# Rescheduling the tail of each graph pass: gather-layer and router steps split up, one late expert unit instead of two, layer-1 weight steps moved into the interleaved chain, router hidden layer moved to another buffer

A Trainium2 kernel in raw Bass, reviewed for correctness before it was run.

## The reference

~~~python
import numpy as np
import jax
import jax.numpy as jnp
def _softmax(x, axis=-1):
    return jax.nn.softmax(x, axis=axis)
def _gelu(x):
    return jax.nn.gelu(x, approximate=True)
def _silu(x):
    return jax.nn.silu(x)
def _sigmoid(x):
    return jax.nn.sigmoid(x)
def _layernorm(x, axis=-1, eps=1e-05):
    m = jnp.mean(x, axis=axis, keepdims=True)
    v = jnp.var(x, axis=axis, keepdims=True)
    return (x - m) / jnp.sqrt(v + eps)
def _scatter_add(tgt, idx, src, axis=0):
    return tgt.at[idx].add(src)
def _segment_sum(src, seg, n):
    return jax.ops.segment_sum(src, seg, n)
kernel_name = 'mk_adj_ffn_d2_adj_r2_0c82df'
def setup_inputs(seed: int=0):
    np.random.seed(seed)
    _w = jnp.asarray
    def _rec_inputs():
        import jax
        import jax.numpy as jnp
        _gk = jax.random.key(seed)
        x = -0.0005146 + 1 * jax.random.normal(jax.random.fold_in(_gk, 1), (8, 1024, 128), jnp.float32)
        _w = (1.0 + jnp.arange(1024, dtype=jnp.float32)) ** (-0.5)
        _w = _w / _w.mean()
        _pij = jnp.clip(0.00390625 * _w[:, None] * _w[None, :], 0.0, 1.0)
        _a = jax.random.uniform(jax.random.fold_in(_gk, 2), (8, 1024, 1024)) < _pij
        adj = _a.astype(jnp.int32)
        return (x, adj)
    x, adj = _rec_inputs()
    def _L0_gnn_setup():
        import jax, jax.numpy as jnp
        import numpy as np
        B, N, C, OUT, S = (4, 1024, 128, 128, 25)
        DENSITY = 0.008
        key = jax.random.key(seed)
        kA, kX, kW = jax.random.split(key, 3)
        A = jax.random.bernoulli(kA, DENSITY, (B, N, N)).astype(jnp.int32)
        X = jax.random.normal(kX, (B, N, C), dtype=jnp.float32)
        W = jax.random.normal(kW, (2 * C, OUT), dtype=jnp.float32) * np.float32(1.0 / np.sqrt(2 * C))
        b = jnp.zeros((OUT,), dtype=jnp.float32)
        return {'A': A, 'X': X, 'W': W, 'b': b}
    _L0_gnn_all = _L0_gnn_setup()
    _L0_gnn_in = {k: v for k, v in _L0_gnn_all.items() if k in ('W', 'b')}
    del _L0_gnn_all
    def _L0_ffn_setup():
        import jax, jax.numpy as jnp
        import numpy as np
        TOP_K = 2
        key = jax.random.key(seed)
        ks = jax.random.split(key, 4)
        B, L, D, H, E = (8, 2048, 128, 512, 8)
        s = 0.02
        return {'x': jax.random.normal(ks[0], (B, L, D), jnp.float32), 'Wg': jax.random.normal(ks[1], (D, E), jnp.float32) * s, 'bg': jnp.zeros((E,), jnp.float32), 'W1': jax.random.normal(ks[2], (E, D, H), jnp.float32) * s, 'b1': jnp.zeros((E, H), jnp.float32), 'W2': jax.random.normal(ks[3], (E, H, D), jnp.float32) * s, 'b2': jnp.zeros((E, D), jnp.float32)}
    _L0_ffn_all = _L0_ffn_setup()
    _L0_ffn_in = {k: v for k, v in _L0_ffn_all.items() if k in ('Wg', 'bg', 'W1', 'b1', 'W2', 'b2')}
    del _L0_ffn_all
    def _L1_gnn_setup():
        import jax, jax.numpy as jnp
        import numpy as np
        UNITS = 128
        NUM_HEADS = 8
        HEAD_DIM = UNITS // NUM_HEADS
        B, N = (8, 1024)
        key = jax.random.key(seed)
        ks = jax.random.split(key, 7)
        node_features = jax.random.normal(ks[0], (B, N, UNITS), dtype=jnp.float32)
        adjacency_matrix = jax.random.randint(ks[1], (B, N, N), 0, 2, dtype=jnp.int32)
        s = 1.0 / np.sqrt(UNITS)
        Wq = jax.random.normal(ks[2], (UNITS, UNITS), dtype=jnp.float32) * s
        Wk = jax.random.normal(ks[3], (UNITS, UNITS), dtype=jnp.float32) * s
        Wv = jax.random.normal(ks[4], (UNITS, UNITS), dtype=jnp.float32) * s
        Wo = jax.random.normal(ks[5], (UNITS, UNITS), dtype=jnp.float32) * s
        bo = jnp.zeros((UNITS,), dtype=jnp.float32)
        return {'node_features': node_features, 'adjacency_matrix': adjacency_matrix, 'Wq': Wq, 'Wk': Wk, 'Wv': Wv, 'Wo': Wo, 'bo': bo}
    _L1_gnn_all = _L1_gnn_setup()
    _L1_gnn_in = {k: v for k, v in _L1_gnn_all.items() if k in ('Wq', 'Wk', 'Wv', 'Wo', 'bo')}
    del _L1_gnn_all
    def _L1_ffn_setup():
        import jax, jax.numpy as jnp
        import numpy as np
        E, D, H, TOP_K = (6, 128, 128, 2)
        ROUTER_H = D // 2
        key = jax.random.key(seed)
        ks = jax.random.split(key, 12)
        s = 1.0 / np.sqrt(D)
        sh = 1.0 / np.sqrt(H)
        sr = 1.0 / np.sqrt(ROUTER_H)
        return {'features': jax.random.normal(ks[0], (8, 2048, D), dtype=jnp.float32), 'router_w1': jax.random.uniform(ks[1], (D, ROUTER_H), jnp.float32, -s, s), 'router_b1': jnp.zeros((ROUTER_H,), jnp.float32), 'router_w2': jax.random.uniform(ks[2], (ROUTER_H, E), jnp.float32, -sr, sr), 'router_b2': jnp.zeros((E,), jnp.float32), 'expert_w1': jax.random.uniform(ks[3], (E, D, H), jnp.float32, -s, s), 'expert_b1': jnp.zeros((E, H), jnp.float32), 'expert_w2': jax.random.uniform(ks[4], (E, H, H), jnp.float32, -sh, sh), 'expert_b2': jnp.zeros((E, H), jnp.float32), 'expert_w3': jax.random.uniform(ks[5], (E, H, D), jnp.float32, -sh, sh), 'expert_b3': jnp.zeros((E, D), jnp.float32)}
    _L1_ffn_all = _L1_ffn_setup()
    _L1_ffn_in = {k: v for k, v in _L1_ffn_all.items() if k in ('router_w1', 'router_b1', 'router_w2', 'router_b2', 'expert_w1', 'expert_b1', 'expert_w2', 'expert_b2', 'expert_w3', 'expert_b3')}
    del _L1_ffn_all
    return {'x': x, 'adj': adj, 'L0_gnn_W': _L0_gnn_in['W'], 'L0_gnn_b': _L0_gnn_in['b'], 'L0_ffn_Wg': _L0_ffn_in['Wg'], 'L0_ffn_bg': _L0_ffn_in['bg'], 'L0_ffn_W1': _L0_ffn_in['W1'], 'L0_ffn_b1': _L0_ffn_in['b1'], 'L0_ffn_W2': _L0_ffn_in['W2'], 'L0_ffn_b2': _L0_ffn_in['b2'], 'L1_gnn_Wq': _L1_gnn_in['Wq'], 'L1_gnn_Wk': _L1_gnn_in['Wk'], 'L1_gnn_Wv': _L1_gnn_in['Wv'], 'L1_gnn_Wo': _L1_gnn_in['Wo'], 'L1_gnn_bo': _L1_gnn_in['bo'], 'L1_ffn_router_w1': _L1_ffn_in['router_w1'], 'L1_ffn_router_b1': _L1_ffn_in['router_b1'], 'L1_ffn_router_w2': _L1_ffn_in['router_w2'], 'L1_ffn_router_b2': _L1_ffn_in['router_b2'], 'L1_ffn_expert_w1': _L1_ffn_in['expert_w1'], 'L1_ffn_expert_b1': _L1_ffn_in['expert_b1'], 'L1_ffn_expert_w2': _L1_ffn_in['expert_w2'], 'L1_ffn_expert_b2': _L1_ffn_in['expert_b2'], 'L1_ffn_expert_w3': _L1_ffn_in['expert_w3'], 'L1_ffn_expert_b3': _L1_ffn_in['expert_b3']}
def reference(x, adj, L0_gnn_W, L0_gnn_b, L0_ffn_Wg, L0_ffn_bg, L0_ffn_W1, L0_ffn_b1, L0_ffn_W2, L0_ffn_b2, L1_gnn_Wq, L1_gnn_Wk, L1_gnn_Wv, L1_gnn_Wo, L1_gnn_bo, L1_ffn_router_w1, L1_ffn_router_b1, L1_ffn_router_w2, L1_ffn_router_b2, L1_ffn_expert_w1, L1_ffn_expert_b1, L1_ffn_expert_w2, L1_ffn_expert_b2, L1_ffn_expert_w3, L1_ffn_expert_b3):
    import jax
    import jax.numpy as jnp
    def _L0_gnn_ref(A, X, W, b):
        import jax, jax.numpy as jnp
        import numpy as np
        B, N, C, OUT, S = (4, 1024, 128, 128, 25)
        DENSITY = 0.008
        mask = A != 0
        neg_inf = jnp.float32(-jnp.inf)
        pri = -jnp.arange(N, dtype=jnp.float32)
        scores = jnp.where(mask, pri, neg_inf)
        vals, idx = jax.lax.top_k(scores, S)
        valid = vals > neg_inf
        feats = jax.vmap(lambda x, i: x[i])(X, idx)
        feats = jnp.where(valid[..., None], feats, neg_inf)
        agg = feats.max(axis=2)
        degree = mask.sum(axis=-1)
        agg = jnp.where((degree <= S)[..., None], jnp.maximum(agg, 0.0), agg)
        h = jnp.concatenate([X, agg], axis=-1)
        out = jax.nn.relu(jnp.einsum('bnf,fo->bno', h, W) + b)
        return out
    def _L0_ffn_ref(x, Wg, bg, W1, b1, W2, b2):
        import jax, jax.numpy as jnp
        import numpy as np
        TOP_K = 2
        B, L, D = x.shape
        E = W1.shape[0]
        xf = x.reshape(-1, D)
        gate_logits = xf @ Wg + bg
        top_w, top_i = jax.lax.top_k(gate_logits, TOP_K)
        top_w = jax.nn.softmax(top_w, axis=-1)
        w_dense = jnp.sum(jax.nn.one_hot(top_i, E, dtype=xf.dtype) * top_w[..., None], axis=1)
        out = jnp.zeros_like(xf)
        for e in range(E):
            h = jax.nn.gelu(xf @ W1[e] + b1[e], approximate=False)
            out = out + w_dense[:, e:e + 1] * (h @ W2[e] + b2[e])
        return out.reshape(B, L, D)
    def _L1_gnn_ref(node_features, adjacency_matrix, Wq, Wk, Wv, Wo, bo):
        import jax, jax.numpy as jnp
        import numpy as np
        UNITS = 128
        NUM_HEADS = 8
        HEAD_DIM = UNITS // NUM_HEADS
        B, N = (8, 1024)
        b, n, _ = node_features.shape
        h, d = (NUM_HEADS, HEAD_DIM)
        q = (node_features @ Wq).reshape(b, n, h, d).transpose(0, 2, 1, 3)
        k = (node_features @ Wk).reshape(b, n, h, d).transpose(0, 2, 1, 3)
        v = (node_features @ Wv).reshape(b, n, h, d).transpose(0, 2, 1, 3)
        scores = jnp.einsum('bhqd,bhkd->bhqk', q, k) / jnp.sqrt(jnp.float32(d))
        mask = adjacency_matrix[:, None, :, :] > 0
        scores = jnp.where(mask, scores, jnp.float32(-1000000000.0))
        w = jax.nn.softmax(scores, axis=-1)
        ctx = jnp.einsum('bhqk,bhkd->bhqd', w, v)
        ctx = ctx.transpose(0, 2, 1, 3).reshape(b, n, h * d)
        return ctx @ Wo + bo
    def _L1_ffn_ref(features, router_w1, router_b1, router_w2, router_b2, expert_w1, expert_b1, expert_w2, expert_b2, expert_w3, expert_b3):
        import jax, jax.numpy as jnp
        import numpy as np
        E, D, H, TOP_K = (6, 128, 128, 2)
        ROUTER_H = D // 2
        rh = jax.nn.relu(features @ router_w1 + router_b1)
        expert_logits = jax.nn.softmax(rh @ router_w2 + router_b2, axis=-1)
        top_w, top_i = jax.lax.top_k(expert_logits, TOP_K)
        routing_weights = jax.nn.softmax(top_w, axis=-1)
        h1 = jax.nn.relu(jnp.einsum('bsd,edh->bseh', features, expert_w1) + expert_b1)
        h2 = jax.nn.relu(jnp.einsum('bseh,ehf->bsef', h1, expert_w2) + expert_b2)
        expert_out = jnp.einsum('bsef,efo->bseo', h2, expert_w3) + expert_b3
        sel = jnp.take_along_axis(expert_out, top_i[:, :, :, None], axis=2)
        combined = jnp.sum(sel * routing_weights[..., None], axis=2)
        return combined
    x = x + _L0_gnn_ref(adj, _layernorm(x, axis=-1), L0_gnn_W, L0_gnn_b)
    x = x + _L0_ffn_ref(_layernorm(x, axis=-1), L0_ffn_Wg, L0_ffn_bg, L0_ffn_W1, L0_ffn_b1, L0_ffn_W2, L0_ffn_b2)
    x = x + _L1_gnn_ref(_layernorm(x, axis=-1), adj, L1_gnn_Wq, L1_gnn_Wk, L1_gnn_Wv, L1_gnn_Wo, L1_gnn_bo)
    x = x + _L1_ffn_ref(_layernorm(x, axis=-1), L1_ffn_router_w1, L1_ffn_router_b1, L1_ffn_router_w2, L1_ffn_router_b2, L1_ffn_expert_w1, L1_ffn_expert_b1, L1_ffn_expert_w2, L1_ffn_expert_b2, L1_ffn_expert_w3, L1_ffn_expert_b3)
    return x
_drawn_inputs = setup_inputs
def setup_inputs(seed=0):
    import zlib
    import numpy as np
    out = dict(_drawn_inputs(seed))
    spreads = {'L0_gnn_b': (0.0, 0.1),
     'L0_ffn_bg': (0.0, 0.1),
     'L0_ffn_b1': (0.0, 0.433),
     'L0_ffn_b2': (0.0, 0.1),
     'L1_gnn_bo': (0.0, 0.1),
     'L1_ffn_router_b1': (0.0, 0.1),
     'L1_ffn_router_b2': (0.0, 0.276),
     'L1_ffn_expert_b1': (0.0, 0.8),
     'L1_ffn_expert_b2': (0.0, 0.38),
     'L1_ffn_expert_b3': (0.0, 0.1)}
    factors = {}
    for name, (base, spread) in spreads.items():
        noise = np.random.default_rng([zlib.crc32(name.encode()), seed]).standard_normal(out[name].shape)
        drawn = base * np.exp(spread * noise) if base else spread * noise
        out[name] = jnp.asarray(drawn.astype(out[name].dtype))
    for name, factor in factors.items():
        out[name] = (out[name] * factor).astype(out[name].dtype)
    return out
~~~

## The kernel before

This version passed the check below.

Parts that the change does not touch are left out, as marked.

~~~python
from contextlib import ExitStack
import concourse.bass as bass
from concourse import mybir
F32 = mybir.dt.float32
BF16 = mybir.dt.bfloat16
F16 = mybir.dt.float16
U8 = mybir.dt.uint8
I32 = mybir.dt.int32
U32 = mybir.dt.uint32
ALU = mybir.AluOpType
ACT = mybir.ActivationFunctionType
AX = mybir.AxisListType
GRAPHS, NODES, C = 8, 1024, 128
P = 128
TILES = NODES // P
HALF = 512
HTILES = HALF // P
SLOTS = 25
TOP = 32
ROUNDS = TOP // 8
ROWS = NODES + 1
E0, HID0 = 8, 512
HC = HID0 // P
E1, RH = 6, 64
EP = 8
HEADS, D = 8, 16
PARTS = 3
PAIRS = 6
QPART = [0, 1, 0, 1, 2, 0]
KPART = [0, 0, 1, 1, 0, 2]
SROWS = PAIRS * D
GH = 4
BIG = float(2 ** 30)
LOWEST = -3.0e38
EPS = 1e-5
ORDER0 = [(hf, e) for hf in range(2) for e in range(E0)]
FINDS_EARLY = 13
ORDER1 = [(hf, e) for hf in range(2) for e in range(E1)]
CLASS_SLOTS = (8, 16)
UNITS_MIDDLE = 2
UNITS_LATE = 2
def spread(main, extra):
    s, done = [], 0
    for n, step in enumerate(main):
        s.append(step)
        upto = (n + 1) * len(extra) // len(main)
        s += extra[done:upto]
        done = upto
    return s + extra[done:]
def weave(scores, main, extra):
    s, tensor, vector, emptied = [], 0.0, 0.0, []
    scores, main, extra = list(scores), list(main), list(extra)
    every = (len([k for k in scores if k[0] == "s"]) * 1.35 + 30) / (len(extra) + 1)
    placed = 0
    while scores or main:
        if extra and tensor >= placed * every:
            placed += 1
            s.append(extra.pop(0))
            vector = max(vector, tensor) + {"find": 5.0 if s[-1][1:] != (0,) else 11.0, "pmax": 4.5}.get(s[-1][0], 0.0)
        elif scores and scores[0][0] != "s":
            if scores[0][0] == "mask":
                vector += 0.9
            s.append(scores.pop(0))
        elif scores and (len(emptied) < 2 or emptied[-2] <= tensor or not main):
            tensor = max(tensor, emptied[-2] if len(emptied) > 1 else 0.0) + 0.43
            vector = max(vector, tensor) + 1.3
            emptied.append(vector)
            s.append(scores.pop(0))
        else:
            if main[0][0] == "acc0":
                vector = max(vector, tensor) + 1.15
            else:
                tensor += 0.87
            s.append(main.pop(0))
    return s + extra
def schedule(att, unit, near, load):
    scores = []
    if att:
        for t in range(TILES):
            scores.append(("mask", t))
            if t + 1 < TILES:
                scores.append(("load_mask", t + 1))
            scores += [("s", t, h) for h in range(HEADS)]
    finds = []
    if near:
        finds += [("deg", 0), ("class", 0)]
        for t in range(TILES):
# ... lines 88 to 97 left out
    def experts0(mine):
        s = []
        for k in range(len(mine) + 1):
            if k < len(mine):
                s += [("up0", mine[k], c) for c in range(HC)]
            if k > 0:
                s += [("down0", mine[k - 1], tt) for tt in range(HTILES)] + [("acc0", mine[k - 1])]
        return s
    units = list(range(len(ORDER0))) if unit else []
    late = units[len(units) - UNITS_LATE:] if att and unit else []
    middle = units[len(units) - UNITS_LATE - UNITS_MIDDLE:-UNITS_LATE] if att and unit else []
    early = units[:len(units) - len(late) - len(middle)]
    groups = [(qh, g) for qh in range(2) for g in range(2)]
    second = []
    if att:
        second = [("mparts",), ("mT",)]
        for n, (qh, g) in enumerate(groups):
            for kc in range(TILES):
                second.append(("st", qh, g, kc))
                if kc == 1 and n > 0:
                    second.append(("fin", *groups[n - 1]))
                if kc == 3 and n == 2:
                    second.append(("proj", 0))
                if kc > 0:
# ... lines 122 to 124 left out
    main = experts0(early)
    if not att and not unit:
        s += finds
    elif not att:
        s += spread(main, finds)
    else:
        cut = FINDS_EARLY if finds else 0
        s += weave(scores, main, finds[:cut]) + second[:1] + experts0(middle[:1])
        s += second[1:2] + experts0(middle[1:])
        s += spread(second[2:], finds[cut:])
    late_up = [[("up0", k, c) for c in range(HC)] for k in late] + [[]] * 5
    late_down = [[("down0", k, tt) for tt in range(HTILES)] for k in late] + [[]] * 5
    late_acc = [[("acc0", k)] for k in late] + [[]] * 5
    if att:
        s += [("fin", 1, 1)] + late_up[0] + [("proj", 1), ("x2",), ("lnv", 3)]
    if near:
        s += [("pmax", TILES - 1)]
    s += late_down[0] + late_up[1]
    if att:
        s += [("ln", 3)]
    s += late_acc[0]
    if att:
        s += [("t1",)]
    s += late_down[1]
    for n in range(2, len(late)):
        s += late_up[n] + late_acc[n - 1]
        if n == 2:
            s += [("cha", 1)]
        s += late_down[n]
    if near:
        s += ([("bias",)] if not unit else [])
    if att and len(late) <= 2:
        s += [("cha", 1)]
    s += late_acc[max(1, len(late) - 1)]
    if unit:
        s += [("take",), ("lnv", 2)]
    if near:
        s += [("load_res",), ("gnn",)]
    if att:
        s += [("chb", 1)]
    if unit:
        s += [("ln", 2)]
    if att:
        s += [("chc", 1)]
    s += [("shift",)]
    chain = []
    if unit:
        chain += [("qT",)]
    if near:
        chain += [("gnn_add",), ("lnv", 1)]
    if unit:
        chain += [("qk", 0)]
    if near:
        chain += [("ln", 1)]
    if unit:
        chain += [("qk", 1)]
    if near:
        chain += [("t0",)]
    if unit:
        chain += [("v",), ("next_mask",)]
    if load:
        chain += [("load_x",)]
    if near:
        chain += [("cha", 0), ("chb", 0), ("chc", 0)]
    if load:
        chain += [("lnv", 0), ("ln", 0), ("store_x",), ("next_adj", 0), ("next_adj", 1)]
    experts1 = []
    if att:
        n1 = len(ORDER1)
        for k in range(n1 + 3):
            if k < n1:
                experts1.append(("u1", k))
            if 1 <= k <= n1:
# ... lines 198 to 200 left out
            if k >= 3:
                experts1.append(("acc1", k - 3))
    s += spread(experts1, chain) if experts1 else chain
    if att:
        s.append(("store",))
    if load and not near:
        s.append(("load_w",))
    return s
def signals(step):
    k = step[0]
    H = lambda *key: [("H", key, 1)]
    Y = lambda *key: [("Y", key, 1)]
    A = lambda *key: [("A", key, 1)]
    if k == "lnv":
        return [("var", ("ln", step[1]), 1), ("sq", ("ln", step[1]), 1)]
    if k == "ln":
        return [("xn0" if step[1] == 0 else "xn", step, 1)]
    if k == "gnn":
        return sum([H("xn", hf) + A("agg", hf) for hf in range(2)], []) + Y("gnn", 0) + Y("gnn", 1)
    if k == "gnn_add":
        return [("x1", step, 1)]
    if k == "take":
        return [("took", step, 1)]
    if k == "load_res":
        return [("resx", step, 16)]
    if k == "load_x":
        return [("xin", step, 16)]
    if k == "store_x":
        return [("tab", step, 16)]
    if k in ("load_adj", "next_adj"):
        return [(f"adj{step[1] % 2}", step, 16)]
# ... lines 232 to 240 left out
        return H(*step) + [("cat", step, 1)]
    if k == "pmax":
        return [(f"gat{step[1] % 2}", step, 16 * SLOTS), ("aggr", step, 1)]
    if k == "qT":
        return H("ta", 0) + H("ta", 1) + A("tq", 0) + A("tq", 1)
    if k == "qk":
        i = step[1]
        return (H("qk", i, 0) + H("qk", i, 1) + [("q1", ("q1", i, 0), 1), ("q1", ("q1", i, 1), 1),
                ("parts", step, 1), ("pd", step, 16), ("stack", step, 16 * PAIRS)])
    if k == "v":
        return H("v", 0) + H("v", 1)
    if k == "t0":
        return H("t0", 0) + H("t0", 1) + A("lg0")
    if k == "t1":
        return H("t1", 0) + H("t1", 1) + A("r1", 0) + A("r1", 1) + A("lg1")
    if k == "cha":
        return ([("dl", ("sm",), 1), ("ed", ("sm",), 1)] if step[1] == 1 else []) + [("dl", step, 1), ("ed", step, 1)]
    if k == "chb":
        return [("wts", step, 1), ("A", ("wT", step[1]), 1)]
    if k == "chc":
        return [("A", ("b", step[1], hf), 1) for hf in range(2)]
    if k == "up0":
        return H(*step)
    if k == "down0":
        return Y("y0", step[1]) if step[2] == HTILES - 1 else []
    if k == "s":
        return [("A", step, 1)]
# ... lines 268 to 273 left out
    if k == "av":
        return Y("av", step[1], step[2]) if step[3] == TILES - 1 else []
    if k == "fin":
        return H("ctx", step[1], step[2])
# ... lines 278 to 286 left out
BANKS = {"A": 2, "H": 2, "Y": 2}
class Pass:
    def __init__(self, before, att, unit, near, load):
        self.att, self.unit, self.near, self.load = att, unit, near, load
        self.steps = schedule(att, unit, near, load)
        self.start = dict(before)
        self.place, self.bank, ring = {}, {}, dict(before["ring"])
        count = {}
        for step in self.steps:
            for name, key, much in signals(step):
                if name in BANKS:
# ... lines 298 to 302 left out
                    self.place[name, key] = count[self.bank[key]]
                else:
                    count[name] = count.get(name, 0) + much
                    self.place[name, key] = count[name]
# ... lines 307 to 313 left out
def graph_kernel(nc, x, adj, gW, gb, Wg, bg, W1, b1, W2, b2, Wq, Wk, Wv, Wo, bo,
                 rw1, rb1, rw2, rb2, ew1, eb1, ew2, eb2, ew3, eb3, out):
    ctx = ExitStack()
    with ctx:
        def sb(name, shape, dt=F32):
            return ctx.enter_context(nc.sbuf_tensor(name, shape, dt))
        def sem(name):
            return ctx.enter_context(nc.semaphore(name))
        table = nc.dram_tensor("table", (ROWS, C), F32, kind="Internal").ap()
        parts_dram = nc.dram_tensor("parts_dram", (2, PARTS, P, NODES), BF16, kind="Internal").ap()
# ... lines 324 to 327 left out
        Wat_sb = sb("Wat_sb", [P, 4, C])
        rw1_sb = sb("rw1_sb", [P, RH])
        rw2_sb = sb("rw2_sb", [RH, E1])
        ew_sb = sb("ew_sb", [P, 3, E1, C])
        gb_b = sb("gb_b", [P, C])
        bo_b = sb("bo_b", [P, C])
        bg_b = sb("bg_b", [P, E0])
        rb2_b = sb("rb2_b", [P, E1])
        bias_T = sb("bias_T", [P, P])
        EB1, EB2, RB1 = E0 * HC, E0 * HC + E1, E0 * HC + 2 * E1
        bias_diag = sb("bias_diag", [2 * TILES * EP, HTILES, C])
        ident = sb("ident", [P, P])
# ... lines 340 to 359 left out
        G = sb("G", [P, 2, SLOTS, C])
# ... lines 361 to 364 left out
        XT = sb("XT", [P, NODES])
        XT2 = sb("XT2", [P, NODES])
        XB = sb("XB", [P, NODES])
# ... lines 368 to 384 left out
        WT = sb("WT", [2 * TILES * EP, P])
# ... lines 386 to 388 left out
        HB = sb("HB", [P, 2, HC, HALF])
# ... lines 390 to 392 left out
        QS = sb("QS", [P, HEADS, NODES], BF16)
        KS = sb("KS", [P, HEADS, NODES], BF16)
        VS = sb("VS", [P, TILES, HEADS * (D + 1) + 32 - (D + 1)])
        VH = VS[:, :, 0:HEADS * (D + 1)].rearrange("p t (h e) -> p t h e", e=D + 1)
        parts = sb("parts", [P, PARTS, NODES], BF16)
        junk = parts[:, 0, :]
        MX = sb("MX", [P, HEADS, TILES])
# ... lines 400 to 405 left out
        XF = mask[:, 0:2, :].rearrange("p a n -> p (a n)").bitcast(F32)
        XQ = HB[:, 1, 0:2, :].rearrange("p a (t c) -> p (a t) c", c=C)
        rest = tmp
        CT = tmp
        ctxn = xn[:, 0:HTILES, :]
        ring_banks = {
            "A": [ctx.enter_context(nc.psum_tensor(f"PA{i}", [P, NODES], F32)) for i in range(2)],
            "H": [ctx.enter_context(nc.psum_tensor(f"PH{i}", [P, HALF], F32)) for i in range(2)],
            "Y": [ctx.enter_context(nc.psum_tensor(f"PY{i}", [P, HALF], F32)) for i in range(2)],
# ... lines 415 to 423 left out
        S = {name: sem(words) for name, words in {
# ... lines 425 to 506 left out
        N_LOADS = 16 * (len(loads) + len(late_loads))
        N_CONST = 6
        @block.sync
        def _(sp):
            sp.wait_ge(s_const, N_CONST)
            sp.dma_start(table[NODES:ROWS, :], zrows).then_inc(S["out"], 16)
            def body(ps, turn, b):
                for step in ps.steps:
                    kind = step[0]
                    if kind == "load_x":
                        if ps.near:
                            sp.wait_ge(*is_taken(ps, turn, ("xn", 1)))
                        sp.dma_start(xn0[:, :, :], x_v[b + 3, :, :, :]).then_inc(S["xin"], 16)
                    elif kind == "load_w":
                        for dst, src in loads + late_loads:
                            sp.dma_start(dst, src).then_inc(s_w, 16)
                    elif kind == "load_res":
                        if ps.unit:
                            sp.wait_ge(*at(ps, turn, "took", ("take",)))
                        sp.dma_start(res_n[:, :, :], x_v[b + 2, :, :, :]).then_inc(S["resx"], 16)
                    elif kind == "store_x":
                        sp.wait_ge(*at(ps, turn, "xn0", ("ln", 0)))
                        sp.dma_start(table[0:NODES, :].rearrange("(t p) c -> p t c", p=P),
                                     xn0[:, :, :]).then_inc(S["tab"], 16)
# ... lines 531 to 562 left out
                    elif kind == "store":
                        sp.wait_ge(*is_taken(ps, turn, ("y1", len(ORDER1) - 1)))
                        sp.dma_start(out_v[b, :, :, :], res_f).then_inc(S["out"], 16)
            over_passes(sp, body)
# ... lines 567 to 615 left out
        def _(dve):
# ... lines 617 to 630 left out
            def norm(ps, turn, step):
# ... lines 632 to 636 left out
                if i == 2 and ps.att:
                    dve.wait_ge(*is_taken(ps, turn, ("t1", 1)))
                    held_by(dve, dve_pad)
                dve.wait_ge(*at(ps, turn, "sq", step))
# ... lines 641 to 644 left out
                if i == 2:
                    dve.drain()
                    for t in range(TILES):
                        ins = dve.tensor_scalar(XQ[:, t, :], xn[:, t, :], keeps[1][:, t:t + 1], None, ALU.mult)
                ins.then_inc(S["xn0" if i == 0 else "xn"], 1)
                dve.drain()
            def find(ps, turn, t):
# ... lines 652 to 655 left out
                which = dve.value_load(degree_class[0:1, t:t + 1], min_val=0, max_val=2)
                dve.wait_ge(*at(ps, turn, f"adj{t % 2}", ("load_adj", t) if t >= 2 else None))
                dve.scalar_tensor_tensor(out=score[:, :], in0=adj_sb[:, t % 2, :], scalar=0,
                                         in1=countdown[:, :], op0=ALU.not_equal,
# ... lines 660 to 674 left out
            def pool_max(ps, turn, t):
# ... lines 676 to 689 left out
                settle(dve.tensor_scalar(agg[:, t, :], agg[:, t, :], floor[:, t:t + 1], None,
                                         ALU.max).then_inc(S["aggr"], 1))
            def gnn_add(ps, turn):
                dve.wait_ge(*at(ps, turn, "resx", ("load_res",)))
                held_by(dve, dve_pad)
                for hf in range(2):
# ... lines 696 to 707 left out
            def two_best(ps, turn, step):
                layer = step[1]
                if layer == 0:
                    dve.wait_ge(*is_full(ps, turn, ("lg0",)))
                    ins = dve.tensor_tensor(lg[:, :, 0:E0],
                                            psum(ps, ("lg0",))[:, 0:TILES * E0].rearrange("p (t e) -> p t e", e=E0),
                                            bg_b[:, :].unsqueeze(1).to_broadcast([P, TILES, E0]), ALU.add)
                    ins.then_inc(*emptied(ps, ("lg0",)))
                    dve.drain()
                    values = lg
                else:
                    dve.wait_ge(*is_full(ps, turn, ("lg1",)))
                    ins = dve.tensor_tensor(lg[:, :, 0:E1],
                                            psum(ps, ("lg1",))[:, 0:TILES * E1].rearrange("p (t e) -> p t e", e=E1),
                                            rb2_b[:, :].unsqueeze(1).to_broadcast([P, TILES, E1]), ALU.add)
                    ins.then_inc(*emptied(ps, ("lg1",)))
                    dve.drain()
                    settle(dve.tensor_reduce(out=dlt[:, :], in_=lg[:, :, 0:E1], axis=AX.X, op=ALU.max))
# ... lines 726 to 817 left out
            def body(ps, turn, b):
                for step in ps.steps:
# ... lines 820 to 847 left out
                    elif kind == "x2":
                        settle(dve.tensor_copy(res_f, res_b[:, :, :]))
                    elif kind == "take":
                        settle(dve.tensor_copy(res_b[:, :, :], res_n[:, :, :]).then_inc(S["took"], 1))
                    elif kind == "qk":
                        split_parts(ps, turn, step[1])
                    elif kind == "mask":
                        t = step[1]
                        if t == TILES // 2:
                            dve.wait_ge(*at(ps, turn, "out"))
                            held_by(dve, dve_pad)
                        dve.wait_ge(*at(ps, turn, "adjm", ("load_mask", t) if t >= 1 else None))
                        settle(dve.tensor_scalar(mask[:, t, :], adjm[:, :], 0, drop[:, t:t + 1],
                                                 ALU.is_le, ALU.mult).then_inc(S["adjmf"], 1))
# ... lines 862 to 919 left out
        def _(act):
            def copy_out(dst, ps, turn, key):
                act.wait_ge(*is_full(ps, turn, key))
                act.activation(dst, psum(ps, key)[:, 0:HALF], ACT.Copy).then_inc(*emptied(ps, key))
            act.wait_ge(s_made, 1)
            def body(ps, turn, b):
                for step in ps.steps:
                    kind = step[0]
                    if kind == "deg":
                        t = step[1]
                        act.wait_ge(*at(ps, turn, f"adj{t % 2}", ("load_adj", t) if t >= 2 else None))
                        act.activation(edges[:, :], adj_sb[:, t % 2, :], ACT.Abs, accum_out=degree[:, :])
                        act.drain()
                        for i in range(2):
                            ins = act.activation(excess[:, i:i + 1], degree[:, :], ACT.Relu, bias=less[:, i:i + 1])
                        ins.then_inc(S["dg"], 1)
                    elif kind == "class":
                        t = step[1]
                        act.wait_ge(*is_full(ps, turn, step))
                        act.activation(above[:, :], psum(ps, step)[0:1, 0:2], ACT.Sign,
                                       accum_out=above_sum[:, :]).then_inc(*emptied(ps, step))
                        act.drain()
                        act.activation(degree_class[0:1, t:t + 1], above_sum[:, :], ACT.Copy).then_inc(S["cat"], 1)
                        act.drain()
                    elif kind == "lnv":
                        act.wait_ge(*at(ps, turn, "var", ("ln", step[1])))
                        act.activation(sq[:, :], sd[:, :], ACT.Sqrt).then_inc(S["sq"], 1)
                    elif kind == "gnn":
                        for hf in range(2):
                            copy_out(XT[:, half[hf]], ps, turn, ("xn", hf))
                            copy_out(XT2[:, half[hf]], ps, turn, ("agg", hf))
                    elif kind == "qT":
                        for hf in range(2):
                            copy_out(XB[:, half[hf]], ps, turn, ("ta", hf))
                        for hf in range(2):
                            copy_out(XT2[:, half[hf]], ps, turn, ("tq", hf))
                    elif kind == "qk":
                        i = step[1]
                        for hf in range(2):
                            key = ("qk", i, hf)
                            act.wait_ge(*is_full(ps, turn, key))
                            if i == 1 and hf == 0:
                                act.wait_ge(*at(ps, turn, "pd", ("qk", 0)))
                            act.activation(parts[:, 0, half[hf]], psum(ps, key)[:, :],
                                           ACT.Copy).then_inc(S["q1"], 1)
                    elif kind == "v":
                        for hf in range(2):
                            key = ("v", hf)
                            act.wait_ge(*is_full(ps, turn, key))
                            act.activation(VH[:, htiles[hf], :, 0:D],
                                                   psum(ps, key)[:, 0:HALF].rearrange("p (t h d) -> p t h d", h=HEADS, d=D),
                                                   ACT.Copy).then_inc(*emptied(ps, key))
                    elif kind == "t0":
                        for hf in range(2):
                            copy_out(XT[:, half[hf]], ps, turn, ("t0", hf))
                    elif kind == "cha":
                        if step[1] == 1:
                            act.wait_ge(*at(ps, turn, "dl", ("sm",)))
                            act.activation(ex[:, :, 0:E1], lg[:, :, 0:E1], ACT.Exp).then_inc(S["ed"], 1)
                        act.wait_ge(*at(ps, turn, "dl", step))
                        act.activation(ed[:, :], dlt[:, :], ACT.Exp).then_inc(S["ed"], 1)
                    elif kind == "up0":
# ... lines 982 to 984 left out
                        act.activation(HB[:, i % 2, c, :], psum(ps, step)[:, :], ACT.Gelu,
                                               bias=bias_T[:, e * HC + c:e * HC + c + 1]).then_inc(*emptied(ps, step))
                    elif kind == "st":
                        _, qh, g, kc = step
                        for pr in range(2):
                            key = (*step, pr)
                            act.wait_ge(*is_full(ps, turn, key))
                            act.activation(HB[:, kc % 2, 2 * pr:2 * pr + 2, :],
                                                   psum(ps, key)[:, :].rearrange("p (h q) -> p h q", h=2),
                                                   ACT.Exp, scale=float(D) ** -0.5).then_inc(*emptied(ps, key))
                    elif kind == "proj":
                        copy_out(XB[:, half[step[1]]], ps, turn, ("ctxT", step[1]))
                    elif kind == "t1":
                        for hf in range(2):
                            copy_out(XF[:, half[hf]], ps, turn, ("t1", hf))
                        for hf in range(2):
                            key = ("r1", hf)
                            act.wait_ge(*is_full(ps, turn, key))
                            act.activation(XT2[0:RH, half[hf]], psum(ps, key)[0:RH, 0:HALF], ACT.Relu,
                                                   bias=bias_T[0:RH, RB1:RB1 + 1]).then_inc(*emptied(ps, key))
                    elif kind in ("u1", "u2"):
                        j = step[1]
                        hf, e = ORDER1[j]
                        act.wait_ge(*is_full(ps, turn, step))
                        k, col = (0, EB1) if kind == "u1" else (2, EB2)
                        act.activation(HB[:, 0, k + j % 2, :], psum(ps, step)[:, :], ACT.Relu,
                                               bias=bias_T[:, col + e:col + e + 1]).then_inc(*emptied(ps, step))
            over_passes(act, body)
        @block.tensor
        def _(pe):
            def transposes(ps, turn, key, src, hf):
# ... lines 1016 to 1026 left out
            def body(ps, turn, b):
                for step in ps.steps:
                    kind = step[0]
                    if kind == "class":
                        pe.wait_ge(*at(ps, turn, "dg", ("deg", step[1])))
                        pe.wait_ge(*is_free(ps, turn, step))
                        pe.matmul(psum(ps, step)[0:1, 0:2], ones[:, :], excess[:, :],
                                  start=True, stop=True).then_inc(*filled(ps, step))
                    elif kind == "bias":
                        pe.wait_ge(s_w, N_LOADS)
                        pe.wait_ge(s_const, N_CONST)
                        pe.transpose(ring_banks["Y"][0][:, 0:P], bias_rows, ident[:, :]).then_inc(s_btp, 1)
                        pe.wait_ge(s_bt, 1)
                    elif kind == "gnn":
                        pe.wait_ge(*at(ps, turn, "xn0"))
                        pe.wait_ge(*at(ps, turn, "aggr", ("pmax", TILES - 1)))
                        for hf in range(2):
                            transposes(ps, turn, ("xn", hf), xn0, hf)
                            transposes(ps, turn, ("agg", hf), agg, hf)
                        for hf in range(2):
                            pe.wait_ge(*is_taken(ps, turn, ("xn", hf)))
                            pe.wait_ge(*is_taken(ps, turn, ("agg", hf)))
                            key = ("gnn", hf)
                            pe.wait_ge(*is_free(ps, turn, key))
                            for tt in range(HTILES):
                                t = hf * HTILES + tt
                                o = psum(ps, key)[:, tt * C:(tt + 1) * C]
                                pe.matmul(o, XT[:, t * P:(t + 1) * P], gW_sb[:, 0, :], start=True, stop=False)
                                ins = pe.matmul(o, XT2[:, t * P:(t + 1) * P], gW_sb[:, 1, :], start=False, stop=True)
                            ins.then_inc(*filled(ps, key))
                    elif kind == "qT":
                        pe.wait_ge(*at(ps, turn, "xn", ("ln", 2)))
                        for hf in range(2):
                            transposes(ps, turn, ("ta", hf), xn, hf)
                        for hf in range(2):
                            transposes(ps, turn, ("tq", hf), XQ, hf)
                    elif kind == "qk":
                        i = step[1]
                        src = (XT2, XB)[i]
                        for hf in range(2):
                            if i == 0:
                                pe.wait_ge(*is_taken(ps, turn, ("tq", hf)))
                            key = ("qk", i, hf)
                            pe.wait_ge(*is_free(ps, turn, key))
                            pe.matmul(psum(ps, key)[:, :], Wat_sb[:, i, :], src[:, half[hf]],
                                             start=True, stop=True).then_inc(*filled(ps, key))
                    elif kind == "v":
                        for hf in range(2):
                            rows_times(ps, turn, ("v", hf), XB, hf, Wat_sb[:, 2, :])
                    elif kind == "t0":
                        pe.wait_ge(*at(ps, turn, "xn", ("ln", 1)))
                        for hf in range(2):
                            transposes(ps, turn, ("t0", hf), xn, hf)
                        pe.wait_ge(*is_taken(ps, turn, ("t0", 0)))
                        pe.wait_ge(*is_taken(ps, turn, ("t0", 1)))
                        pe.wait_ge(*is_free(ps, turn, ("lg0",)))
                        for t in range(TILES):
                            ins = pe.matmul(psum(ps, ("lg0",))[:, t * E0:(t + 1) * E0], XT[:, t * P:(t + 1) * P],
                                            Wg_sb[:, :], start=True, stop=True)
                        ins.then_inc(*filled(ps, ("lg0",)))
                    elif kind == "chb":
                        layer = step[1]
                        pe.wait_ge(*at(ps, turn, "wts", step))
                        key = ("wT", layer)
                        pe.wait_ge(*is_free(ps, turn, key))
                        pe.transpose(psum(ps, key)[:, 0:P], wts[layer][:, :, :].rearrange("p t e -> p (t e)"),
                                     ident[:, :]).then_inc(*filled(ps, key))
                    elif kind == "chc":
                        layer = step[1]
                        pe.wait_ge(*is_taken(ps, turn, ("wT", layer)))
                        for hf in range(2):
# ... lines 1098 to 1100 left out
                            rows = slice(first_row, first_row + HTILES * EP)
                            pe.matmul(psum(ps, key)[:, 0:HALF], WT[rows, :],
                                      bias_diag[rows, :, :].rearrange("k t c -> k (t c)"),
                                      start=True, stop=True).then_inc(*filled(ps, key))
                    elif kind == "up0":
                        _, i, c = step
                        hf, e = ORDER0[i]
                        pe.wait_ge(*is_free(ps, turn, step))
                        pe.matmul(psum(ps, step)[:, :], W1_sb[:, e, c * P:(c + 1) * P], XT[:, half[hf]],
                                         start=True, stop=True).then_inc(*filled(ps, step))
                    elif kind == "down0":
# ... lines 1112 to 1124 left out
                    elif kind == "s":
# ... lines 1126 to 1129 left out
                        for hf in range(2):
                            ins = pe.matmul(psum(ps, step)[:, half[hf]], QS[0:SROWS, h, t * P:(t + 1) * P],
                                            KS[0:SROWS, h, half[hf]], start=True, stop=True)
                        ins.then_inc(*filled(ps, step))
                    elif kind == "mT":
# ... lines 1135 to 1142 left out
                    elif kind == "st":
# ... lines 1144 to 1146 left out
                        for pr in range(2):
                            key = (*step, pr)
                            pe.wait_ge(*is_free(ps, turn, key))
                            for hh in range(2):
                                h = g * GH + 2 * pr + hh
                                o = psum(ps, key)[:, half[hh]]
                                pe.matmul(o, KS[0:SROWS + PARTS, h, kc * P:(kc + 1) * P],
                                          QS[0:SROWS + PARTS, h, half[qh]], start=True, stop=False)
                                for qt in range(HTILES):
                                    ins = pe.matmul(o[:, qt * P:(qt + 1) * P],
# ... lines 1157 to 1179 left out
                        ins.then_inc(*filled(ps, key))
                    elif kind == "proj":
                        qh = step[1]
                        pe.wait_ge(*is_taken(ps, turn, ("ctx", qh, 0)))
                        pe.wait_ge(*is_taken(ps, turn, ("ctx", qh, 1)))
                        transposes(ps, turn, ("ctxT", qh), ctxn, 0)
                        pe.wait_ge(*is_taken(ps, turn, ("ctxT", qh)))
                        rows_times(ps, turn, ("proj", qh), XB, qh, Wat_sb[:, 3, :])
                    elif kind == "t1":
                        pe.wait_ge(*at(ps, turn, "xn", ("ln", 3)))
                        for hf in range(2):
                            transposes(ps, turn, ("t1", hf), xn, hf)
                        for hf in range(2):
                            pe.wait_ge(*is_taken(ps, turn, ("t1", hf)))
                            key = ("r1", hf)
                            pe.wait_ge(*is_free(ps, turn, key))
                            pe.matmul(psum(ps, key)[0:RH, 0:HALF], rw1_sb[:, :], XF[:, half[hf]],
                                             start=True, stop=True).then_inc(*filled(ps, key))
                        pe.wait_ge(*is_taken(ps, turn, ("r1", 0)))
                        pe.wait_ge(*is_taken(ps, turn, ("r1", 1)))
                        pe.wait_ge(*is_free(ps, turn, ("lg1",)))
                        for t in range(TILES):
                            ins = pe.matmul(psum(ps, ("lg1",))[:, t * E1:(t + 1) * E1], XT2[0:RH, t * P:(t + 1) * P],
                                            rw2_sb[:, :], start=True, stop=True)
                        ins.then_inc(*filled(ps, ("lg1",)))
                    elif kind == "u1":
                        hf, e = ORDER1[step[1]]
                        pe.wait_ge(*is_free(ps, turn, step))
                        pe.matmul(psum(ps, step)[:, :], ew_sb[:, 0, e, :], XF[:, half[hf]],
                                         start=True, stop=True).then_inc(*filled(ps, step))
                    elif kind == "u2":
                        j = step[1]
                        hf, e = ORDER1[j]
                        pe.wait_ge(*is_taken(ps, turn, ("u1", j)))
                        pe.wait_ge(*is_free(ps, turn, step))
# ... lines 1215 to 1227 left out
_INS = ['x', 'adj', 'L0_gnn_W', 'L0_gnn_b', 'L0_ffn_Wg', 'L0_ffn_bg', 'L0_ffn_W1', 'L0_ffn_b1', 'L0_ffn_W2',
# ... lines 1229 to 1231 left out
def kernel(**inputs):
# ... lines 1233 to 1237 left out
    for name in _INS:
        a = np.ascontiguousarray(inputs[name])
        arrays[f"in_{name}"] = a
        args.append(nc.dram_tensor(f"in_{name}", a.shape, mybir.dt.from_np(a.dtype), kind="ExternalInput").ap())
    out = nc.dram_tensor("out_x", (GRAPHS, NODES, C), F32, kind="ExternalOutput").ap()
# ... lines 1243 to 1246 left out
~~~

## The change

The change shortens the stretch between attention and the layer-1 experts, where the tensor engine waits on other engines. It splits `gnn`, `t1` and `t0` into separate transpose and matmul steps (`gT`/`gnn`, `t1`/`r1`/`lg1`, `t0`/`lg0`) so that other work can fill the waits. It puts the router's hidden layer in `XB`, so that `XT2` is free for the gather-layer transposes at the same time. `chb 1`, `lnv 2`, `chc 1`, `ln 2` and `shift` join the chain spread among the layer-1 expert steps, `gnn_add` moves ahead within it, and the placement of the late expert units and the finds is retuned.

~~~diff
--- before.py
+++ after.py
@@ -33,13 +33,13 @@
 BIG = float(2 ** 30)
 LOWEST = -3.0e38
 EPS = 1e-5
 ORDER0 = [(hf, e) for hf in range(2) for e in range(E0)]
-FINDS_EARLY = 13
+FINDS_EARLY = 10
 ORDER1 = [(hf, e) for hf in range(2) for e in range(E1)]
 CLASS_SLOTS = (8, 16)
 UNITS_MIDDLE = 2
-UNITS_LATE = 2
+UNITS_LATE = 1
 def spread(main, extra):
     s, done = [], 0
     for n, step in enumerate(main):
         s.append(step)
@@ -49,9 +49,9 @@
     return s + extra[done:]
 def weave(scores, main, extra):
     s, tensor, vector, emptied = [], 0.0, 0.0, []
     scores, main, extra = list(scores), list(main), list(extra)
-    every = (len([k for k in scores if k[0] == "s"]) * 1.35 + 30) / (len(extra) + 1)
+    every = (len([k for k in scores if k[0] == "s"]) * 1.35 + 15) / (len(extra) + 1)
     placed = 0
     while scores or main:
         if extra and tensor >= placed * every:
             placed += 1
@@ -144,35 +144,49 @@
         s += [("ln", 3)]
     s += late_acc[0]
     if att:
         s += [("t1",)]
-    s += late_down[1]
+    s += late_down[1][:2]
+    if att:
+        s += [("r1",)]
+    s += late_down[1][2:3]
+    if near and not unit:
+        s += [("bias",)]
+    if near:
+        s += [("gT",)]
+    if att:
+        s += [("lg1",)]
+    s += late_down[1][3:]
     for n in range(2, len(late)):
         s += late_up[n] + late_acc[n - 1]
         if n == 2:
             s += [("cha", 1)]
         s += late_down[n]
     if near:
-        s += ([("bias",)] if not unit else [])
+        s += [("gnn",)]
     if att and len(late) <= 2:
         s += [("cha", 1)]
     s += late_acc[max(1, len(late) - 1)]
     if unit:
-        s += [("take",), ("lnv", 2)]
+        s += [("take",)]
     if near:
-        s += [("load_res",), ("gnn",)]
+        s += [("load_res",)]
+    chain = []
     if att:
-        s += [("chb", 1)]
+        chain += [("chb", 1)]
     if unit:
-        s += [("ln", 2)]
+        chain += [("lnv", 2)]
+    if near:
+        chain += [("gnn_add",)]
     if att:
-        s += [("chc", 1)]
-    s += [("shift",)]
-    chain = []
+        chain += [("chc", 1)]
+    if unit:
+        chain += [("ln", 2)]
+    chain += [("shift",)]
     if unit:
         chain += [("qT",)]
     if near:
-        chain += [("gnn_add",), ("lnv", 1)]
+        chain += [("lnv", 1)]
     if unit:
         chain += [("qk", 0)]
     if near:
         chain += [("ln", 1)]
@@ -181,8 +195,10 @@
     if near:
         chain += [("t0",)]
     if unit:
         chain += [("v",), ("next_mask",)]
+    if near:
+        chain += [("lg0",)]
     if load:
         chain += [("load_x",)]
     if near:
         chain += [("cha", 0), ("chb", 0), ("chc", 0)]
@@ -214,10 +230,12 @@
     if k == "lnv":
         return [("var", ("ln", step[1]), 1), ("sq", ("ln", step[1]), 1)]
     if k == "ln":
         return [("xn0" if step[1] == 0 else "xn", step, 1)]
+    if k == "gT":
+        return sum([H("xn", hf) + A("agg", hf) for hf in range(2)], [])
     if k == "gnn":
-        return sum([H("xn", hf) + A("agg", hf) for hf in range(2)], []) + Y("gnn", 0) + Y("gnn", 1)
+        return Y("gnn", 0) + Y("gnn", 1)
     if k == "gnn_add":
         return [("x1", step, 1)]
     if k == "take":
         return [("took", step, 1)]
@@ -249,11 +267,15 @@
                 ("parts", step, 1), ("pd", step, 16), ("stack", step, 16 * PAIRS)])
     if k == "v":
         return H("v", 0) + H("v", 1)
     if k == "t0":
-        return H("t0", 0) + H("t0", 1) + A("lg0")
+        return H("t0", 0) + H("t0", 1)
     if k == "t1":
-        return H("t1", 0) + H("t1", 1) + A("r1", 0) + A("r1", 1) + A("lg1")
+        return H("t1", 0) + H("t1", 1)
+    if k == "r1":
+        return A("r1", 0) + A("r1", 1)
+    if k in ("lg0", "lg1"):
+        return A(k)
     if k == "cha":
         return ([("dl", ("sm",), 1), ("ed", ("sm",), 1)] if step[1] == 1 else []) + [("dl", step, 1), ("ed", step, 1)]
     if k == "chb":
         return [("wts", step, 1), ("A", ("wT", step[1]), 1)]
@@ -943,9 +965,9 @@
                         act.drain()
                     elif kind == "lnv":
                         act.wait_ge(*at(ps, turn, "var", ("ln", step[1])))
                         act.activation(sq[:, :], sd[:, :], ACT.Sqrt).then_inc(S["sq"], 1)
-                    elif kind == "gnn":
+                    elif kind == "gT":
                         for hf in range(2):
                             copy_out(XT[:, half[hf]], ps, turn, ("xn", hf))
                             copy_out(XT2[:, half[hf]], ps, turn, ("agg", hf))
                     elif kind == "qT":
@@ -996,12 +1018,13 @@
                         copy_out(XB[:, half[step[1]]], ps, turn, ("ctxT", step[1]))
                     elif kind == "t1":
                         for hf in range(2):
                             copy_out(XF[:, half[hf]], ps, turn, ("t1", hf))
+                    elif kind == "r1":
                         for hf in range(2):
                             key = ("r1", hf)
                             act.wait_ge(*is_full(ps, turn, key))
-                            act.activation(XT2[0:RH, half[hf]], psum(ps, key)[0:RH, 0:HALF], ACT.Relu,
+                            act.activation(XB[0:RH, half[hf]], psum(ps, key)[0:RH, 0:HALF], ACT.Relu,
                                                    bias=bias_T[0:RH, RB1:RB1 + 1]).then_inc(*emptied(ps, key))
                     elif kind in ("u1", "u2"):
                         j = step[1]
                         hf, e = ORDER1[j]
@@ -1036,14 +1059,15 @@
                         pe.wait_ge(s_w, N_LOADS)
                         pe.wait_ge(s_const, N_CONST)
                         pe.transpose(ring_banks["Y"][0][:, 0:P], bias_rows, ident[:, :]).then_inc(s_btp, 1)
                         pe.wait_ge(s_bt, 1)
-                    elif kind == "gnn":
+                    elif kind == "gT":
                         pe.wait_ge(*at(ps, turn, "xn0"))
                         pe.wait_ge(*at(ps, turn, "aggr", ("pmax", TILES - 1)))
                         for hf in range(2):
                             transposes(ps, turn, ("xn", hf), xn0, hf)
                             transposes(ps, turn, ("agg", hf), agg, hf)
+                    elif kind == "gnn":
                         for hf in range(2):
                             pe.wait_ge(*is_taken(ps, turn, ("xn", hf)))
                             pe.wait_ge(*is_taken(ps, turn, ("agg", hf)))
                             key = ("gnn", hf)
@@ -1076,8 +1100,9 @@
                     elif kind == "t0":
                         pe.wait_ge(*at(ps, turn, "xn", ("ln", 1)))
                         for hf in range(2):
                             transposes(ps, turn, ("t0", hf), xn, hf)
+                    elif kind == "lg0":
                         pe.wait_ge(*is_taken(ps, turn, ("t0", 0)))
                         pe.wait_ge(*is_taken(ps, turn, ("t0", 1)))
                         pe.wait_ge(*is_free(ps, turn, ("lg0",)))
                         for t in range(TILES):
@@ -1188,19 +1213,21 @@
                     elif kind == "t1":
                         pe.wait_ge(*at(ps, turn, "xn", ("ln", 3)))
                         for hf in range(2):
                             transposes(ps, turn, ("t1", hf), xn, hf)
+                    elif kind == "r1":
                         for hf in range(2):
                             pe.wait_ge(*is_taken(ps, turn, ("t1", hf)))
                             key = ("r1", hf)
                             pe.wait_ge(*is_free(ps, turn, key))
                             pe.matmul(psum(ps, key)[0:RH, 0:HALF], rw1_sb[:, :], XF[:, half[hf]],
                                              start=True, stop=True).then_inc(*filled(ps, key))
+                    elif kind == "lg1":
                         pe.wait_ge(*is_taken(ps, turn, ("r1", 0)))
                         pe.wait_ge(*is_taken(ps, turn, ("r1", 1)))
                         pe.wait_ge(*is_free(ps, turn, ("lg1",)))
                         for t in range(TILES):
-                            ins = pe.matmul(psum(ps, ("lg1",))[:, t * E1:(t + 1) * E1], XT2[0:RH, t * P:(t + 1) * P],
+                            ins = pe.matmul(psum(ps, ("lg1",))[:, t * E1:(t + 1) * E1], XB[0:RH, t * P:(t + 1) * P],
                                             rw2_sb[:, :], start=True, stop=True)
                         ins.then_inc(*filled(ps, ("lg1",)))
                     elif kind == "u1":
                         hf, e = ORDER1[step[1]]
~~~

## The check

The check is the build for the chip, then a run in the instruction-level simulator with its race detector on. The run must end, and the outputs must be finite and agree with the reference within bounds. The ways it can end:

A. it passes
B. a data race: two accesses to the same memory (SBUF, PSUM or DRAM) that nothing orders, a PSUM bank conflict among them
C. a semaphore race: a wait that different increments can meet, or an increment or clear that is not ordered with a wait and can change what the wait sees
D. deadlock or hang: instructions wait on each other for ever, whether the build finds the cycle, the simulator stops, or the run times out
E. NaN or inf turns up in an output or on the way
F. wrong values: finite, but they differ from the reference by more than the check allows
G. a read of memory that was never written or still holds another tile's data, or an access out of bounds
H. the build refuses the kernel: no space, an operand or instruction that the hardware rules do not allow, or a check of the builder such as low-precision accumulation
I. the chip stops the program with an error

## The review, before the run

The passes run load, near, unit and att for successive graphs. Every engine walks the same step list, and ring banks are numbered in that order.

**Ring banks A, H, Y.** The splits keep the totals: `t1` goes from H2+A3 to H2, A2, A1; `gnn` from H2+A2+Y2 to H2+A2, Y2; `t0` likewise. The keys still match, since `A(k)` gives `("lg1",)`. `lg1` may reuse the bank of `agg 0`, which ACT empties in `gT`, an earlier step. Late `is_taken` waits, such as `lg0` on `t0` where `v` stands between them, are already met. Safe.

**XB.** ACT's `r1` write waits for the `r1` matmul, which follows the `proj 1` reads in PE order. `lg1` waits `is_taken` of both `r1` halves. The next writer, the `ta` copy, waits on a transpose issued after `lg1`. Safe.

**XT and XT2.** The last `up0` precedes `gT` on PE. `gnn` waits on all four copies. `tq` and `t0` overwrite only after later PE fills. `lg0` still makes PE wait for XT before the next pass's `up0`. Safe.

**HB / XQ.** Unit 15 uses `HB[:, 1]`, after the last `av` in PE order. `ln 2` writes XQ after `acc0 15`, so `down0 15` has finished reading. The layer-1 experts write only `HB[:, 0]`. Safe.

**res_n / res_b.** `take`, then `load_res` waiting on `took`, then `gnn_add` waiting on `resx`. `lnv 2` must work from `res_b`, so `gnn_add` between `lnv 2` and `ln 2` should do no harm. The `ln 2` before `shift` order is kept.

**Late lists.** With one late unit, `late_down[1]` and `late_acc[1]` are empty lists, so nothing is lost or doubled. `bias` still precedes any Y use in its only pass.

**Deadlock.** Layer-1 output 0 (main index 5) needs a Y bank that `gnn_add` empties. In the full pass the chain has 24 steps against 48, so `gnn_add` lands after index 5. Without load it has 18 steps and lands after index 7. Both come before `acc1 0` at index 9, so DVE reaches `gnn_add` without needing that output. No cycle.

**Layer-1 weights, the least trusted place.** Previously `chb 1` and `chc 1` were appended before `spread(experts1, chain)`, so they always preceded every `acc1`. Now `chain += [("chb", 1)]` puts them inside the spread, and their position depends on the chain's length. `chb` produces the routing weights (`("wts", step, 1)`), and `acc1` must apply them per token. Both run on DVE in list order, and no visible semaphore ties `acc1` to the new weights.

Taking one output step per unit, the 12 units make 48 main steps, with `acc1 0` at index 9, `acc1 1` at 13 and `acc1 2` at 17. `spread` releases by `upto = (n + 1) * len(extra) // len(main)`:
- full pass, 24 chain steps: `chb 1` after index 1, in time;
- att+unit+near, 18 steps: after index 2, in time;
- att+unit, about 10 steps: after index 4, in time;
- att only, the last graph: the chain is `chb 1`, `chc 1`, `shift`. The first is released when (n+1)·3 ≥ 48, after index 15.

In the last pass, `acc1 0` and `acc1 1` therefore run before `chb 1`. They use the `wts[1]` left by graph 6 for experts 0 and 1 on the first 512 nodes of graph 7. Splitting the output step into four would still leave two accumulations ahead of `chb 1`.

The stale weights are initialised and finite, so the NaN fill would not speak, and nor would the race detector, provided the DVE steps drain between writer and reader. A wrongly included or dropped expert at weight near 0.5 shifts outputs by roughly 0.1, far above fp32 rounding. Only a loose bound over the whole output could hide it.

The remaining doubt is same-engine settling in DVE code not shown, for instance `chc 1` now directly before `acc1 0`.

A 0.09, B 0.05, C 0.01, D 0.04, E 0.01, F 0.77, G 0.01, H 0.01, I 0.01

Forecast: F

## The result

The version gave wrong values.

~~~text
output 0 (8, 1024, 128): relative error 2.194e-02 (under 2e-2 is asked for); farthest at (7, 214, 57): -1.0253500938415527 for -1.6690229177474976
~~~

## The repair

A later version passed the same check. Against the failing version:

~~~diff
--- before.py
+++ after.py
@@ -165,20 +165,22 @@
         s += [("gnn",)]
     if att and len(late) <= 2:
         s += [("cha", 1)]
     s += late_acc[max(1, len(late) - 1)]
     if unit:
         s += [("take",)]
     if near:
         s += [("load_res",)]
     chain = []
-    if att:
+    if att and near:
         chain += [("chb", 1)]
+    elif att:
+        s += [("chb", 1)]
     if unit:
         chain += [("lnv", 2)]
     if near:
         chain += [("gnn_add",)]
     if att:
         chain += [("chc", 1)]
     if unit:
         chain += [("ln", 2)]
     chain += [("shift",)]
@@ -212,18 +214,19 @@
                 experts1.append(("u1", k))
             if 1 <= k <= n1:
                 experts1.append(("u2", k - 1))
             if 2 <= k <= n1 + 1:
                 experts1.append(("y1", k - 2))
             if k >= 3:
                 experts1.append(("acc1", k - 3))
     s += spread(experts1, chain) if experts1 else chain
     if att:
+        assert s.index(("chb", 1)) < s.index(("acc1", 0))
         s.append(("store",))
     if load and not near:
         s.append(("load_w",))
     return s
 def signals(step):
     k = step[0]
     H = lambda *key: [("H", key, 1)]
     Y = lambda *key: [("Y", key, 1)]
     A = lambda *key: [("A", key, 1)]
~~~

## Which parts matter

Each of these was run through the same check:

- only the part of the repair at lines 174 to 176 (from `if att:`) of the failing version: passed the check
- only the part of the repair at lines 221 to 221 (from `s.append(("store",))`) of the failing version: was refused by the build ("AssertionError:  /   line 1271, in kernel: graph_kernel(nc, *args, out) /   line 464, in graph_kernel: passes.append((g, Pass(state, *parts_of)))")

## Why

**The fault.** The change moved the step `("chb", 1)` from the fixed list `s` into `chain`, with `if att:` / `chain += [("chb", 1)]`. `chb` produces the routing weights, as its signal `("wts", step, 1)` shows. The `acc1` steps apply them. In the old order, `s += [("chb", 1)]` came before `s += spread(experts1, chain)`, so every pass made its weights before any accumulate.

In the new order the place of `chb 1` depends on how long the chain is. `spread` releases a chain step only when `upto = (n + 1) * len(extra) // len(main)` reaches it.

**Counting it out.** With 12 expert units, the loop in the repair's context gives 48 main steps: 12 each of `u1`, `u2`, `y1` and `acc1`. The round k = 3 is the first with all four, so `acc1 0` stands at index 9, `acc1 1` at 13 and `acc1 2` at 17.

- With near, unit and load the chain has 24 steps, and `chb 1` follows index 1.
- With near and unit only it has 18 steps, and `chb 1` follows index 2.
- With unit only it has 10 steps, and `chb 1` follows index 4.
- With attention alone the chain is `chb 1`, `chc 1`, `shift`. The first release needs (n + 1) · 3 ≥ 48, so `chb 1` follows index 15.

In that last kind of pass `acc1 0` and `acc1 1` therefore stand ahead of `chb 1`. They are units `(0, 0)` and `(0, 1)` of `ORDER1`: experts 0 and 1 on the first 512 nodes. They apply whatever weights the previous pass left.

A pass without unit, near or load is the last graph's, graph 7. The farthest element, `(7, 214, 57)`, is in graph 7 and in the first 512 nodes, which matches. There the result is -1.025 for -1.669, an error of about 0.64.

The stale weights are initialised and finite, so neither the NaN fill nor a read check has anything to report. By the review's reading, writer and reader are both VectorE steps in list order, and the run reported no race between them. The body of `acc1` is left out above.

The affected part lies within half of one graph in eight, at most one sixteenth of the output. That fits a total of 2.194e-02 against a bound of 2e-2. The exact error measure is not shown.

**The repair.** The lines that cure it are `if att and near:` and `elif att:` / `s += [("chb", 1)]`. A pass without near now gets `chb 1` before the spread, as the old version did. Run alone, this part passed the check. It restores the order of production and use, so it is a cure and does not merely quiet the check.

`assert s.index(("chb", 1)) < s.index(("acc1", 0))` cures nothing. Run alone it was refused by the build with an `AssertionError` from `passes.append(...)`. That independently confirms that at least one pass of the failing version has `chb 1` after `acc1 0`. It is a guard against a later retuning of the chain.

`chc 1` stays in the chain. In the repaired attention-only pass the chain is `chc 1` and `shift`, so `chc 1` is released after index 23, well after the first accumulates, and the version passes. Its late place was not the fault.

**Not settled.** The message of the assert does not name the pass. By the counts it is the attention-only one. The unit-only pass was already in order, so for that pass the repair's `elif` is more than was needed. A version that moved the step only for the attention-only pass was not run.

## On a chip

Yes: the Trainium skill, in "PSUM — Partial Sum Buffer", states that VectorE's queue is strict FIFO, so the chip would run the two accumulates with the old weights just as listed and return finite wrong numbers within the first half of the last graph, with nothing in the code shown to raise an error. No chip run is shown.

## The review in hindsight

The review was right, in the letter and in the cause. The deciding step was to work out `spread` separately for each kind of pass: "The first is released when (n+1)·3 ≥ 48, after index 15", set against `acc1 0` at 9 and `acc1 1` at 13. A reader who counted only the full pass, with 24 chain steps, would have found `chb 1` after index 1 and closed the suspicion.

It also predicted the place, experts 0 and 1 on the first 512 nodes of graph 7, and the farthest element lies there. The step layout it assumed, "one output step per unit", is confirmed by the loop printed in the repair.

The one soft spot is how sure it was of the size. It wrote "Only a loose bound over the whole output could hide it", and 2.194e-02 against 2e-2 shows that the bound came close to doing so. The review did not weigh that at most one sixteenth of the output is affected.

## What to carry to other kernels

When a step moves from a fixed place into a list that is interleaved in proportion to its length, recompute its position for every variant of the list, the shortest above all: the first and last trips of a pipeline have the fewest fillers. When a producer and a consumer sit on one in-order engine, list order decides which of them runs first (it does not by itself make the written data visible to the next instruction), and here a wrong order left finite stale data that only the comparison with the reference caught. State such an order as an assertion where the schedule is built; here that assertion alone stopped the faulty version at build time.
